# A change to a kernel

A Trainium2 kernel in raw Bass. Each change is traced through the code before it is run; then its result is given, and at the end why.

## The inputs

From the reference program:

~~~python
kernel_name = 'mk_decoder_preln_d4_seqx_r8_b63dd3'
~~~

The reference program's inputs, by name, type and shape:

~~~text
x: float32 [8, 128, 128]
ctx_1024: float32 [8, 128, 128]
mask_Bx1xSxS2_ik1: int32 [8, 1, 128, 128]
L0_attn_Wi: float32 [128, 128]
L0_attn_Wf: float32 [128, 128]
L0_attn_Wg: float32 [128, 128]
L0_attn_Wo: float32 [128, 128]
L0_attn_ni: float32 [128]
L0_attn_nf: float32 [128]
L0_attn_ng: float32 [128]
L0_attn_no: float32 [128]
L0_attn_nout: float32 [128]
L0_xattn_Wq: float32 [128, 128]
L0_xattn_Wk: float32 [128, 128]
L0_xattn_Wv: float32 [128, 128]
L0_xattn_Wo: float32 [128, 128]
L0_xattn_q_norm_w: float32 [8]
L0_xattn_k_norm_w: float32 [8]
L0_ffn_Wg: float32 [128, 8]
L0_ffn_bg: float32 [8]
L0_ffn_We: float32 [8, 128, 128]
L0_ffn_be: float32 [8, 128]
L1_attn_WQ: float32 [128, 128]
L1_attn_WK: float32 [128, 128]
L1_attn_WV: float32 [128, 128]
L1_attn_WO: float32 [128, 128]
L1_xattn_Wq: float32 [128, 128]
L1_xattn_bq: float32 [128]
L1_xattn_Wkv: float32 [128, 256]
L1_xattn_bkv: float32 [256]
L1_xattn_Wo: float32 [128, 128]
L1_xattn_bo: float32 [128]
L1_ffn_Wg: float32 [128, 6]
L1_ffn_bg: float32 [6]
L1_ffn_W1: float32 [6, 128, 256]
L1_ffn_b1: float32 [6, 256]
L1_ffn_W2: float32 [6, 256, 128]
L1_ffn_b2: float32 [6, 128]
L2_attn_Wq: float32 [128, 128]
L2_attn_Wk: float32 [128, 128]
L2_attn_Wv: float32 [128, 128]
L2_attn_Wo: float32 [128, 128]
L2_attn_omega: float32 [128, 64]
L2_attn_W1: float32 [128, 512]
L2_attn_b1: float32 [512]
L2_attn_W2: float32 [512, 128]
L2_attn_b2: float32 [128]
L2_attn_gamma: float32 [128]
L2_attn_beta: float32 [128]
L2_xattn_Wq: float32 [128, 128]
L2_xattn_bq: float32 [128]
L2_xattn_Wk: float32 [128, 128]
L2_xattn_bk: float32 [128]
L2_xattn_Wv: float32 [128, 128]
L2_xattn_bv: float32 [128]
L2_xattn_Wo: float32 [128, 128]
L2_xattn_bo: float32 [128]
L2_ffn_gate_w: float32 [16, 128]
L2_ffn_w_gate: float32 [16, 128, 64]
L2_ffn_w_up: float32 [16, 128, 64]
L2_ffn_w_down: float32 [16, 64, 128]
L2_ffn_sw_gate: float32 [128, 64]
L2_ffn_sw_up: float32 [128, 64]
L2_ffn_sw_down: float32 [64, 128]
L3_attn_W_KQV: float32 [384, 128]
L3_attn_W_O: float32 [128, 128]
L3_xattn_Wk: float32 [128, 128]
L3_xattn_Wv: float32 [128, 128]
L3_xattn_bv: float32 [128]
L3_xattn_Wq: float32 [128, 128]
L3_xattn_bq: float32 [128]
L3_xattn_Wo: float32 [128, 128]
L3_xattn_bo: float32 [128]
L3_ffn_routing_token: float32 [128]
L3_ffn_light_gamma: float32 [128]
L3_ffn_light_w1: float32 [128, 64]
L3_ffn_light_b1: float32 [64]
L3_ffn_light_w2: float32 [64, 128]
L3_ffn_light_b2: float32 [128]
L3_ffn_heavy_gamma: float32 [128]
L3_ffn_heavy_w1: float32 [128, 512]
L3_ffn_heavy_b1: float32 [512]
L3_ffn_heavy_w2: float32 [512, 128]
L3_ffn_heavy_b2: float32 [128]
~~~

## The kernel

This version passes the check below. Parts that the changes do not touch are left out, as marked.

~~~python
from contextlib import ExitStack
import numpy as np
import concourse.bass as bass
from concourse import mybir
F32 = mybir.dt.float32
BF16 = mybir.dt.bfloat16
I32 = mybir.dt.int32
ALU = mybir.AluOpType
ACT = mybir.ActivationFunctionType
AX = mybir.AxisListType
P = 128
B = 8
GB = 4
GROUPS = B // GB
W4 = GB * P
H = 16
HD = P // H
HG = 4
VW = 32
E0, E1, E2, K2 = 8, 6, 16, 8
HID1 = 256
HE2 = 64
MH, MD = 2, 64
MAGIC = 12582912.0
NEG = -1.0e30
LAYERS = ["pre", "L0a", "L0x", "L0f", "L1a", "L1x", "L1f", "L2a", "L2x", "L2f", "L3a", "L3x", "L3f"]
DESCENT = 50
ROUND = 6
PICKED = float(min(128 * 9 // 8, P))
STAGES = len(LAYERS) - 1
EVEN_FIRST = np.concatenate([np.arange(h * HD, (h + 1) * HD) for h in [*range(0, H, 2), *range(1, H, 2)]])
# ... lines 32 to 48 left out
ROWS = [("ni", P), ("nf", P), ("ng", P), ("nout", P), ("no", P), ("qn", HD), ("kn", HD), ("bg0", E0), ("bg1", E1),
        ("L1x_bv", P), ("L1x_bo", P), ("L2a_b2", P), ("L2x_bv", P), ("L2x_bo", P), ("L3x_bv", P), ("L3x_bo", P),
        ("L3f_lb2", P), ("L3f_hb2", P), ("L3f_rt", P)]
COLS = [("L1x_bq", 1), ("L1x_bk", 1), ("L2x_bq", 1), ("L2x_bk", 1), ("L3x_bq", 1), ("L1f_b1", 2 * E1),
        ("L2a_b1", 4), ("gamma", 1), ("beta", 1), ("L3f_lg", 1), ("L3f_lb1", 1), ("L3f_hg", 1), ("L3f_hb1", 4)]
CONSTS = [("ident", P), ("heads", HG), ("heads_x", HG), ("c0", HD), ("s0", HD), ("c3", HD), ("s3", HD), ("keepT", P), ("tri", E0 * E0), ("ident3", E2)]
BCONSTS = [("identb", P), ("causalb", P), ("alibi", H * P)]
def offsets(plan):
    at, out = 0, {}
    for name, n in plan:
        out[name] = (at, n)
        at += n
    return out, at
WPLAN = weight_plan()
WOFF, NW = offsets([x for v in WPLAN.values() for x in v])
ROFF, NR = offsets(ROWS)
COFF, NC = offsets(COLS)
KOFF, NK = offsets(CONSTS)
BOFF, NB = offsets(BCONSTS)
def weave(*programs):
    at = [next(p, None) for p in programs]
    while any(a is not None for a in at):
        i = min((a, i) for i, a in enumerate(at) if a is not None)[1]
        at[i] = next(programs[i], None)
def build(nc, x_d, ctx_d, mask_d, w_d, r_d, c_d, k_d, b_d, out_d, marks):
    stack = ExitStack()
    known = dict(marks)
    def sb(name, shape, dt=F32):
        return stack.enter_context(nc.sbuf_tensor(name, shape, dt))
# ... lines 78 to 104 left out
            def own(name, shape, dt=F32):
                return sb(f"{name}{g}", shape, dt)
# ... lines 107 to 144 left out
    ps = stack.enter_context(nc.psum_tensor("ps", [P, 8 * 512], F32))
    def banks_of(g):
        def bank(i, n=1):
            return ps[:, (4 * g + i) * 512:(4 * g + i + n) * 512]
        return bank
    all_banks = ps[:, :].rearrange("p (b c) -> p b c", c=512)
    def pair(g, half):
        return all_banks[:, 4 * g + 2 * half:4 * g + 2 * half + 2, :]
    def heads_of(pr2):
        return pr2.rearrange("p i (j k) -> p i j k", j=HG)
    def w(name, rows=P):
        at, n = WOFF[name]
        return wt[0:rows, at:at + n]
    def row(name, rows=P):
        at, n = ROFF[name]
        return rowt[0:rows, at:at + n]
    def col(name, i=0, rows=P):
        return colt[0:rows, COFF[name][0] + i:COFF[name][0] + i + 1]
    def const(name):
        at, n = KOFF[name]
        return kt[:, at:at + n]
    def four(t):
        return t.rearrange("p (b d) -> p b d", b=GB)
    ident = const("ident")
    def bconst(name):
        at, n = BOFF[name]
        return bt[:, at:at + n]
    identb = bconst("identb")
    causalb = bconst("causalb")
    alibi = bconst("alibi").rearrange("p (h k) -> p h k", k=P)
    loaded = {n: stack.enter_context(nc.semaphore(f"loaded_{n}"))
              for n in list(WPLAN) + ["rows", "consts", "alibi", "x0", "x1", "ctx0", "ctx1", "mask0", "mask1"]}
    stored = stack.enter_context(nc.semaphore("stored"))
    descent = stack.enter_context(nc.semaphore("descent_step"))
    semaphores = {f"pre_{e}": stack.enter_context(nc.semaphore(f"pre_{e}")) for e in ("tensor", "vector", "gpsimd")}
    semaphores |= {f"{l}_{e}{g}": stack.enter_context(nc.semaphore(f"{l}_{e}{g}"))
                   for l in LAYERS[1:] for e in ("tensor", "vector", "scalar", "gpsimd") for g in range(GROUPS)}
    class Steps:
        def __init__(self, who, group=None):
            self.who, self.group, self.count = who, group, {}
        def begin(self, layer):
            self.layer = layer
            self.sem = f"{layer}_{self.who}" + ("" if self.group is None else str(self.group))
        def step(self, name=None):
            n = self.count[self.sem] = self.count.get(self.sem, 0) + 1
            if name is not None:
                marks[self.group, f"{self.layer}.{name}"] = (self.sem, n)
            return semaphores[self.sem], 1
        def at(self, name, group=None):
            g = None if name.startswith("pre.") else self.group if group is None else group
            sem, n = known.get((g, name), ("pre_vector", 1))
            return semaphores[sem], n
        def last(self, back=0):
            return semaphores[self.sem], self.count[self.sem] - back
    def beat(turn, k=0):
        return 30 + 10 * turn + k
    BEHIND = {"L0f": 5.5, "L1x": 4.5, "L1f": 10.5, "L2x": 4.5, "L2f": 5.5, "L3x": 4.5}
    def ahead(n, l, k):
        return n - 1, (35 + k / 10 if l == "L2x" else beat(2 * GB + 1, k))
    SCALES = {l: (float(P if l == "L2x" else HD) ** -0.5,) * 2 for l in ("L0x", "L1a", "L2x", "L3a")}
    SCALES["L1x"] = (float(HD) ** -0.5, 0.5)
    UNITS = 2 * GB
    HH = H // 2
    LEAD = 3
    LAST_BIAS = {"L1x": "L1x_bo", "L2a": "L2a_b2", "L2x": "L2x_bo", "L3x": "L3x_bo", "L3f": "L3f_lb2"}
    def keys_of(t, b):
        return t.KT[:, b * P:(b + 1) * P].unsqueeze(1).to_broadcast([P, HG, P])
    def own_head(l):
        return const("heads_x" if l == "L1x" else "heads").unsqueeze(2).to_broadcast([P, HG, P])
# ... lines 214 to 216 left out
        def load_weights(l):
            at = WOFF[WPLAN[l][0][0]][0]
            n = sum(c for _, c in WPLAN[l])
            sp.dma_start(wt[:, at:at + n], w_d[:, at:at + n]).then_inc(loaded[l], 16)
# ... lines 221 to 242 left out
    def _(pool):
# ... lines 244 to 255 left out
        def program(g):
            s, t = Steps("gpsimd", g), tiles[g]
            def rsqrt(out, src, name):
                pool.wait_ge(*s.at(f"{s.layer}.{name}"))
                pool.tensor_tensor(out, src, negh[:, :], ALU.pow).then_inc(*s.step(name + "_r"))
            def spread_keys(n, l):
                first = 0 if l in ("L1x", "L2x") else 1
                for b in range(first, GB):
# ... lines 264 to 267 left out
                    if b == first:
                        pool.wait_ge(*s.at(f"{l}.KT"))
                        if l == "L0x":
                            for other in range(GROUPS):
                                pool.wait_ge(*s.at("L0x.qrot", other))
                        if first == 0:
                            pool.wait_ge(*s.at(f"{l}.xn"))
                    if b >= 2:
                        pool.wait_ge(*s.at(f"{l}.S{b - 2}"))
# ... lines 277 to 279 left out
            def add_bias(n, phase, l):
                if l in LAST_BIAS:
                    yield n, phase
                    pool.wait_ge(*s.at(f"{l}.xn"))
                    pool.tensor_tensor(t.x[:, :, :], t.x[:, :, :], row(LAST_BIAS[l]).unsqueeze(1).to_broadcast([P, GB, P]), ALU.add)\
                        .then_inc(*s.step("xb"))
            for n, l in enumerate(LAYERS[1:STAGES + 1]):
# ... lines 287 to 304 left out
                if l == "L0f":
                    for e in range(2, E0, 2):
                        yield n, 22 + 4 * e
                        pool.wait_ge(*s.at(f"L0f.x{e}.{GB - 1}"))
                        if e > 2:
                            pool.wait_ge(*s.last())
                        pool.tensor_tensor(t.hid[:, 0, :], t.hid[:, 0, :], t.hid[:, e // 2, :], ALU.add).then_inc(*s.step(f"sum{e}"))
                if l in ("L2f", "L3f"):
                    yield n, 2
# ... lines 314 to 317 left out
    def _(pe):
        def mm(out, lhsT, rhs, start=True, stop=True, **k):
            return pe.matmul(out, lhsT, rhs, start=start, stop=stop, **k)
# ... lines 321 to 323 left out
        def program(g):
            s, t, bank = Steps("tensor", g), tiles[g], banks_of(g)
            x, xn, xnT, ctxT, QT, KT, pr, PT, hid = t.x, t.xn, t.xnT, t.ctxT, t.QT, t.KT, t.pr, t.PT, t.hid
            def seq(bk, b):
                return bank(bk)[:, b * P:(b + 1) * P]
            def turn_rows(bk, src, name):
                for b in range(GB):
                    ins = pe.transpose(seq(bk, b), src[:, b, :], ident)
                ins.then_inc(*s.step(name))
            def project_rows(bk, srcT, weight, name):
                for b in range(GB):
                    ins = mm(seq(bk, b), srcT[:, b * P:(b + 1) * P], weight)
                ins.then_inc(*s.step(name))
            def project_cols(bk, srcT, weight, name):
                mm(bank(bk), weight, srcT[:, :]).then_inc(*s.step(name))
            def attend(n, l):
                def masked(b, r):
                    out = bank(r)
                    if l == "L1x":
                        mm(out, identb, alibi[:, HG * r:HG * r + HG, :], stop=False)
                    else:
                        mask = t.dmask[:, b, :] if l == "L2x" else causalb
                        mm(out, identb, mask.unsqueeze(1).to_broadcast([P, HG, P]), stop=False)
                def scores(b):
                    pe.wait_ge(*s.at(f"{l}.keys{b}"))
                    for i in range(GB):
                        r = 32 * i
                        ins = mm(bank(i), QT[r:r + 32, b * P:(b + 1) * P], t.KTm[r:r + 32, b % 2, :, :], start=False, tile_position=(r, 0))
                    ins.then_inc(*s.step(f"S{b}"))
                def turned(u):
                    pe.wait_ge(*s.at(f"{l}.sub{u}"))
                    for j in range(HH):
                        ins = pe.transpose(heads_of(pair(g, u % 2))[:, j // HG, j % HG, :], pr[:, (u % 2) * HH + j, :], ident)
                    ins.then_inc(*s.step(f"T{u}"))
                def weighted(u):
                    b, half = divmod(u, 2)
                    pe.wait_ge(*s.at(f"{l}.exp{u}"))
                    for j in range(HH):
                        at = 32 * (j % HG)
                        ins = mm(bank(2 * half)[at:at + 32, j // HG * P:(j // HG + 1) * P], t.vaug[:, b, HH * half + j, :], PT[:, half * HH + j, :],
                                 tile_position=(0, at))
                    ins.then_inc(*s.step(f"O{u}"))
                def back(b):
                    for i in range(GB):
                        ins = pe.transpose(seq((b + 1) % GB, i), t.ot[b][:, i * P:(i + 1) * P], ident)
                    ins.then_inc(*s.step(f"OR{b}"))
# ... lines 370 to 408 left out
                    yield n, beat(2 * GB + 1, 2)
                pe.wait_ge(*s.at(f"{l}.OT{UNITS - 1}"))
                back(1)
                back(GB - 1)
            def out_proj(n, l, weight):
                yield n, (beat(2 * GB - 1, 8) if g == 0 else 130)
                pe.wait_ge(*s.at(f"{l}.co{GB - 1}"))
                turn_rows(3 * g, t.co, "coTp")
                yield n, (beat(2 * GB + 1, 1) if g == 0 else 131)
                pe.wait_ge(*s.at(f"{l}.coT"))
                project_rows(3 - 3 * g, t.coT, weight, "y")
            def gates(bk, weight, n):
                for b in range(GB):
                    ins = mm(bank(bk)[:, b * n:(b + 1) * n], xnT[:, b * P:(b + 1) * P], weight)
                ins.then_inc(*s.step("lg"))
            def turn_keys():
                pe.wait_ge(*s.at("L0a.x"))
                pe.wait_ge(*s.at("L0x.krot"))
                turn_rows(1, t.td, "KTp")
            def turn_gates(n, l, k, phase):
                yield n, phase
                pe.wait_ge(*s.at(f"{l}.gw"))
                for b in range(GB):
                    ins = pe.transpose(bank(3)[0:k, b * P:(b + 1) * P], t.gw[:, b, 0:k], ident)
                ins.then_inc(*s.step("gwTp"))
            def gate_bias(n, l, k, bias, phase):
                yield n, phase
                pe.wait_ge(*s.at(f"{l}.gwT"))
                for b in range(GB):
                    ins = mm(seq(3, b), t.gwTT[0:k, b * P:(b + 1) * P], bias)
                ins.then_inc(*s.step("gb"))
            for n, l in enumerate(LAYERS[1:STAGES + 1]):
# ... lines 441 to 457 left out
                        for h in range(MH):
                            r = slice(MD * h, MD * h + MD)
                            ins = mm(seq(h, m), w(f"L2a_w{'qk'[m]}")[r, :], w("L2a_om")[r, :], tile_position=(MD * h, 0))
                    ins.then_inc(*s.step("zwp"))
                if l not in ("L0a", "L3f"):
                    yield n, (BEHIND[l] if g and l in BEHIND else 2)
                    pe.wait_ge(*s.at(f"{l}.xn"))
                    turn_rows(3, xn, "xnTp")
                if l == "L0a":
                    yield n, 2
                    pe.wait_ge(loaded[f"ctx{g}"], 16)
                    turn_rows(3, t.cin, "cTp")
                    yield n, 4
                    pe.wait_ge(*s.at("L0a.q3"))
                    pe.wait_ge(*s.at("L0a.q3a"))
# ... lines 473 to 488 left out
                    if g == GROUPS - 1:
                        yield n, 7
                        pe.wait_ge(*p.at("pre.gwn"))
                        pe.transpose(bank(3)[:, 0:E2], gwn[:, :], ident[0:E2, 0:E2]).then_inc(*p.step("gwTp"))
                    yield n, 12.5
                    pe.wait_ge(*s.at("L0a.ctxT"))
                    if g == 0:
                        pe.wait_ge(loaded["L0x"], 16)
                    pe.wait_ge(*s.at("L0a.ms1"))
                    project_rows(2, ctxT, w("L0x_wk"), "k")
# ... lines 499 to 509 left out
                if l in ("L0x", "L3a"):
# ... lines 511 to 514 left out
                        project_rows(1, xnT, w("L3a_wk"), "k")
                        project_rows(2, xnT, w("L3a_wv"), "v")
                    if l == "L0x" and g == 0:
                        yield n, 6
                        turn_keys()
                    yield n, 8
                    pe.wait_ge(*s.at(f"{l}.qrot"))
                    turn_rows(0, t.tc, "QTp")
                    if l == "L3a":
                        pe.wait_ge(*s.at("L3a.krot"))
                        turn_rows(1, t.td, "KTp")
                    elif g == GROUPS - 1:
                        turn_keys()
                    yield n, 20
                    yield from attend(n, l)
                    yield from out_proj(n, l, w(f"{l}_wo"))
                if l == "L1a":
                    yield n, 4
                    pe.wait_ge(*s.at("L1a.xnT"))
                    project_cols(0, xnT, w("L1a_wq"), "q")
                    project_cols(1, xnT, w("L1a_wk"), "k")
# ... lines 536 to 542 left out
                if l == "L0f":
                    yield n, 4
                    pe.wait_ge(*s.at("L0f.xnT"))
                    gates(3, w("L0f_wg"), E0)
                    for e in range(E0):
                        yield n, (5 if e < 3 else 10 + 4 * e)
                        if e >= 3:
                            pe.wait_ge(*s.at(f"L0f.x{e - 3}.{GB - 1}"))
                        for b in range(GB):
                            ins = mm(seq(e % 3, b), xnT[:, b * P:(b + 1) * P], w("L0f_we")[:, e * P:(e + 1) * P])
# ... lines 553 to 557 left out
                if l == "L1f":
                    yield n, 4
                    pe.wait_ge(*s.at("L1f.xnT"))
                    gates(3, w("L1f_wg"), E1)
                    def hidden(e):
                        for c in range(2):
                            k = 2 * e + c
                            if k >= 2:
                                pe.wait_ge(*s.at(f"L1f.h{k - 2}"))
                            mm(bank(c), w("L1f_w1")[:, k * P:(k + 1) * P], xnT[:, :]).then_inc(*s.step(f"a{k}"))
                    yield n, 10
                    hidden(0)
                    for e in range(E1):
# ... lines 571 to 576 left out
                        yield n, 22 + 4 * e
                        pe.wait_ge(*s.at(f"L1f.h{2 * e + 1}"))
                        if e:
                            pe.wait_ge(*s.at(f"L1f.x{e - 1}.{GB - 1}"))
                        for b in range(GB):
                            for c in range(2):
# ... lines 583 to 585 left out
                if l == "L2a":
                    def features(m, b):
                        return bank(2 * m, 2)[:, MH * b * P:MH * (b + 1) * P]
# ... lines 589 to 613 left out
                    for h in range(MH):
                        pe.wait_ge(*s.at(f"L2a.Am{h}"))
                        for b in range(GB):
                            ins = mm(bank(h)[:, b * (MD + 1):(b + 1) * (MD + 1)], pr[:, GB * h + b, :], t.vv[:, b, h, :])
                        ins.then_inc(*s.step(f"O{h}"))
                    yield n, (22, 24.5)[g]
                    pe.wait_ge(*s.at("L2a.co3"))
                    turn_rows(2, t.co, "coTp")
                    yield n, (22.7, 26)[g]
                    pe.wait_ge(*s.at("L2a.coT"))
                    project_rows(3, t.coT, w("L2a_wo"), "y")
                    yield n, (25, 30)[g]
                    pe.wait_ge(*s.at("L2a.hn"))
                    turn_rows(2, t.tc, "hTp")
                    yield n, (28, 34)[g]
                    pe.wait_ge(*s.at("L2a.hT"))
# ... lines 630 to 637 left out
                if l == "L2f":
                    yield n, 4
                    pe.wait_ge(*s.at("L2f.xnT"))
                    gates(3, gwT[:, :], E2)
                    def gate_up(c):
                        if c:
                            pe.wait_ge(*s.at(f"L2f.mul{c - 1}"))
                        r = P if c < 8 else HE2
                        mm(bank(0)[0:r, :], w("L2f_wg")[:, c * P:(c + 1) * P] if c < 8 else w("L2f_sg"), xnT[:, :]).then_inc(*s.step(f"g{c}"))
                        mm(bank(1)[0:r, :], w("L2f_wu")[:, c * P:(c + 1) * P] if c < 8 else w("L2f_su"), xnT[:, :]).then_inc(*s.step(f"u{c}"))
                    for c in range(LEAD):
                        yield n, 5 + 4 * c
                        gate_up(c)
                    yield n, 16
                    pe.wait_ge(*s.at("L2f.gws"))
                    gwsTp = bank(2).bitcast(BF16)
                    for b in range(GB):
                        ins = pe.transpose(gwsTp[0:3 * E2, b * P:(b + 1) * P], t.gws[:, b, :, :].rearrange("p s e -> p (s e)"), identb)
                    ins.then_inc(*s.step("gwsTp"))
                    yield n, 18
                    pe.wait_ge(*s.at("L2f.gwsT"))
                    for c in range(10):
                        yield n, 20 + 4 * c
                        if c < 8:
                            if c:
                                pe.wait_ge(*s.at(f"L2f.act{c - 1}"))
                            mm(bank(2), pairs[:, c * P:(c + 1) * P], t.gwsT[:, :]).then_inc(*s.step(f"spread{c}"))
                        if c >= 1:
                            d = c - 1
                            r = P if d < 8 else HE2
                            pe.wait_ge(*s.at(f"L2f.act{d}" if d < 8 else "L2f.mul8"))
                            for b in range(GB):
                                ins = mm(seq(3, b), hid[0:r, d % 4, b * P:(b + 1) * P],
# ... lines 671 to 675 left out
                if l == "L3x":
                    yield n, 4
                    pe.wait_ge(*s.at("L3x.xnT"))
                    project_cols(0, xnT, w("L3x_wq"), "q")
                    yield n, 6
                    pe.wait_ge(*s.at("L3x.QT"))
                    pe.wait_ge(*s.at("L3x.KT"))
                    for b in range(GB):
                        ins = mm(seq(3, b), QT[:, b * P:(b + 1) * P], KT[:, b * P:(b + 1) * P])
                    ins.then_inc(*s.step("S"))
                    yield n, 10
                    pe.wait_ge(*s.at("L3x.p"))
                    turn_rows(0, pr, "Tp")
                    yield n, 12
                    pe.wait_ge(*s.at("L3x.V"))
                    pe.wait_ge(*s.at("L3x.PT"))
                    for b in range(GB):
                        ins = mm(seq(1, b), t.tc[:, b, :], PT[:, b, :])
                    ins.then_inc(*s.step("O"))
                    yield n, 14
                    pe.wait_ge(*s.at("L3x.coT"))
                    project_rows(2, t.coT, w("L3x_wo"), "y")
                if l == "L3f":
                    if g == GROUPS - 1:
                        yield n, 3
                        pe.wait_ge(*s.at("L3f.rs", 0))
                        pe.wait_ge(*s.at("L3f.rs"))
                        pe.transpose(bank(2)[0:B, 0:P], rt_s[:, :], ident).then_inc(*s.step("sT"))
                    yield n, 4
                    pe.wait_ge(*s.at("L3f.xr"))
# ... lines 706 to 725 left out
                    for b in range(GB):
                        if g == GROUPS - 1 and b == 2:
                            pe.wait_ge(*s.at("L3f.f"))
                            pe.transpose(banks_of(0)(3)[:, 0:B], rt_e[:, :], ident[0:B, 0:B]).then_inc(*s.step("fT"))
                        for c in range(4):
                            ins = mm(seq(2, b), hid[:, c, b * P:(b + 1) * P], w("L3f_hw2")[:, c * P:(c + 1) * P], start=False,
# ... lines 732 to 735 left out
    def _(act):
# ... lines 737 to 740 left out
        def program(g):
            s, t, bank = Steps("scalar", g), tiles[g], banks_of(g)
            QT, KT, pr, PT, hid, tc = t.QT, t.KT, t.pr, t.PT, t.hid, t.tc
            def read(out, src, need, name):
                act.wait_ge(*s.at(f"{s.layer}.{need}"))
                act.activation(out, src, ACT.Copy).then_inc(*s.step(name))
            def rounded(k, name):
                act.wait_ge(*s.at(f"L0a.{name}_s"))
                for i in range(k - k // 3, k):
                    act.activation(t.ta[:, i, :], t.ta[:, i, :], ACT.Identity, scale=t.s12b[:, i:i + 1], bias=magic[:, 0:1]).then_inc(*s.step(name + "a"))
            def logarithm(m, need):
                part = slice(m * GB * H, (m + 1) * GB * H)
                act.wait_ge(*s.at(need))
                act.activation(t.y2[:, part], t.v2[:, part], ACT.Ln, bias=tiny[:, 0:1], scale=1.0 / HD).then_inc(*s.step("log"))
            def inverse_root(m, name):
                part = slice(m * GB * H, (m + 1) * GB * H)
                act.wait_ge(*s.last())
                act.activation(t.y2[:, part], t.y2[:, part], ACT.Exp, scale=-0.5).then_inc(*s.step(name))
            def values():
                act.wait_ge(*s.at(f"{s.layer}.v"))
                V = bank(2).rearrange("p (b h d) -> p b h d", b=GB, h=H)
                act.activation(t.vaug[:, :, :, 0:HD], V, ACT.Copy).then_inc(*s.step("vaug"))
            def attend(n, l):
                def exponentials(u):
                    half = u % 2
                    act.wait_ge(*s.at(f"{l}.T{u}"))
                    if u >= 2:
                        act.wait_ge(*s.at(f"{l}.O{u - 2}"))
                    act.activation(PT[:, half * HH:(half + 1) * HH, :].rearrange("p (i j) k -> p i j k", i=2), heads_of(pair(g, half)),
                                   ACT.Exp, scale=SCALES[l][half]).then_inc(*s.step(f"exp{u}"))
                def weighted_out(u):
                    b, half = divmod(u, 2)
                    read(t.ot[b][:, 2 * half * P:2 * (half + 1) * P], bank(2 * half)[:, 0:2 * P], f"O{u}", f"OT{u}")
                for b in range(GB):
                    turn = 2 * b + g
                    yield n, beat(turn - 1, 5)
                    exponentials(2 * b)
                    yield n, beat(turn, 0)
                    exponentials(2 * b + 1)
                    weighted_out(2 * b)
                    weighted_out(2 * b + 1)
                yield n, (beat(2 * GB - 1, 8) if g == 0 else 130)
                read(t.coT[:, :], bank(3 * g), "coTp", "coT")
            for n, l in enumerate(LAYERS[1:STAGES + 1]):
# ... lines 785 to 802 left out
                if l == "L2a" and g == 0:
                    yield n, 0.5
                    act.wait_ge(*s.at("L2a.zwp"))
                    act.activation(zw[:, :].rearrange("p (m h k) -> p m h k", m=2, h=MH),
                                   bank(0, MH).rearrange("p (h c) -> p h c", h=MH)[:, :, 0:2 * P].rearrange("p h (m k) -> p m h k", m=2), ACT.Copy, scale=float(MD) ** -0.25).then_inc(*s.step("zw"))
                yield n, ((7.85 if l == "L1f" else BEHIND[l]) if g and l in BEHIND else 2)
                if l not in ("L0a", "L3f"):
                    read(t.xnT[:, :], bank(3), "xnTp", "xnT")
                if l == "L0a":
# ... lines 812 to 820 left out
                    for b in range(GB):
                        act.activation(tc[:, b, :], bank(1)[:, b * P:(b + 1) * P], ACT.Exp, scale=t.ndeq[:, b:b + 1]).then_inc(*s.step("ef"))
                    yield n, 8
                    act.wait_ge(*s.at("L0a.u"))
                    act.activation(t.tb, four(bank(0)), ACT.Square).then_inc(*s.step("i2"))
                    act.activation(t.ta[:, GB:2 * GB, :], t.td[:, :, :], ACT.Square).then_inc(*s.step("u2"))
                    yield n, 9
# ... lines 828 to 830 left out
                    act.wait_ge(*s.last())
                    act.activation(tc[:, :, :], tc[:, :, :], ACT.Exp, scale=-float(P)).then_inc(*s.step("f128"))
                    yield n, 12.5
                    act.wait_ge(*s.at("L0a.k"))
                    act.activation(t.ta[:, GB:2 * GB, :], four(bank(2)), ACT.Square).then_inc(*s.step("ksq"))
                    read(t.td[:, :, :], four(bank(2)), "k", "kraw")
                    yield n, 13
# ... lines 838 to 973 left out
    def _(dve):
        def wide(v, n=P):
            return v.unsqueeze(2).to_broadcast([P, v.shape[1], n])
        def over(v, n=GB):
            return v.unsqueeze(1).to_broadcast([P, n, v.shape[1]])
# ... lines 979 to 1016 left out
        def program(g):
# ... lines 1018 to 1020 left out
            def variance(src, eps, name):
                for b in range(GB):
                    dve.bn_stats(t.st[:, b, :], src[:, b, :]).then_inc(*s.step())
                for b in range(GB):
                    dve.wait_ge(*s.last(GB - 1))
                    dve.bn_aggr(t.mv[:, b, :], t.st[:, b, :]).then_inc(*s.step())
                dve.wait_ge(*s.last())
                dve.tensor_scalar(t.ve[:, :], t.mv[:, :, 1], eps, None, ALU.add).then_inc(*s.step(name))
            def square_norm(mul, add, op):
                dve.wait_ge(*s.at(f"{s.layer}.var_r"))
                dve.tensor_tensor(s4[:, 0:GB], t.rs[:, :], t.rs[:, :], ALU.mult).then_inc(*s.step())
                dve.wait_ge(*s.last())
                dve.tensor_tensor(s4[:, 0:GB], s4[:, 0:GB], t.mv[:, :, 1], ALU.mult).then_inc(*s.step())
                dve.wait_ge(*s.last())
                dve.tensor_scalar(s4[:, 0:GB], s4[:, 0:GB], mul, add, ALU.mult, op).then_inc(*s.step("ms"))
            def squares(src):
                for b in range(GB):
                    dve.scalar_tensor_tensor(tb[:, b, :], src[:, b, :], 1.0, src[:, b, :], ALU.mult, ALU.mult,
                                             accum_out=s4[:, b:b + 1]).then_inc(*s.step())
                dve.wait_ge(*s.last())
            def mean_square(src, eps, name):
                squares(src)
                dve.tensor_scalar(s4[:, 0:GB], s4[:, 0:GB], 1.0 / P, eps, ALU.mult, ALU.add).then_inc(*s.step(name))
            def by_rms(dst, src, weight=None):
                for b in range(GB):
                    if weight is None:
                        dve.tensor_scalar(dst[:, b, :], src[:, b, :], s4b[:, b:b + 1], None, ALU.mult).then_inc(*s.step())
                    else:
                        dve.scalar_tensor_tensor(dst[:, b, :], src[:, b, :], s4b[:, b:b + 1], row(weight), ALU.mult, ALU.mult).then_inc(*s.step())
                dve.wait_ge(*s.last())
            def rounded(k, name):
                for i in range(k - k // 3):
                    dve.tensor_scalar(ta[:, i, :], ta[:, i, :], s12b[:, i:i + 1], MAGIC, ALU.mult, ALU.add).then_inc(*s.step(name))
            def scale_of(k, factor, name):
                dve.wait_ge(*s.last())
                dve.tensor_scalar(s12[:, 0:k], s12[:, 0:k], 1e-5, None, ALU.max).then_inc(*s.step())
                dve.wait_ge(*s.last())
                dve.reciprocal(s12b[:, 0:k], s12[:, 0:k]).then_inc(*s.step())
                dve.wait_ge(*s.last())
                every = s12b[:, 0:k].rearrange("p (j b) -> p j b", b=GB)
                dve.scalar_tensor_tensor(every, every, 127.0, over(factor, k // GB), ALU.mult, ALU.mult).then_inc(*s.step(name + "_s"))
                dve.wait_ge(*s.last())
                rounded(k, name)
            def mean_of_heads(m, name):
                part = t.v2[:, m * GB * H:(m + 1) * GB * H]
                dve.tensor_reduce(part, ta[:, m * GB:m * GB + GB, :].rearrange("p b (h d) -> p (b h) d", h=H), AX.X, ALU.add).then_inc(*s.step(name))
            def rotate(v, cos, sin, out, name, swap):
                h = GB * H
                tmp = ta[:, 8:12, :].rearrange("p b (h d) -> p (b h) d", h=H)
                o = out[:, :, :].rearrange("p b (h d) -> p (b h) d", h=H)
                dve.tensor_tensor(o, v, cos.unsqueeze(1).to_broadcast([P, h, HD]), ALU.mult).then_inc(*s.step())
                one, two = (slice(0, HD // 2), slice(HD // 2, HD)) if swap == "half" else (slice(0, HD, 2), slice(1, HD, 2))
                for a, b in ((one, two), (two, one)):
                    dve.tensor_tensor(tmp[:, :, a], v[:, :, b], sin[:, a].unsqueeze(1).to_broadcast([P, h, HD // 2]), ALU.mult).then_inc(*s.step())
                dve.wait_ge(*s.last())
                dve.tensor_tensor(out[:, :, :], out[:, :, :], ta[:, 8:12, :], ALU.add).then_inc(*s.step(name))
                dve.wait_ge(*s.last())
            def first_keys(l):
                dve.wait_ge(*s.at(f"{l}.KT"))
                dve.tensor_tensor(t.KTm[:, 0, :, :], keys_of(t, 0), own_head(l), ALU.mult).then_inc(*s.step("keys0"))
            def attend(n, l):
                def normal():
                    dve.wait_ge(*s.at(f"{l}.OR1"))
                    O = all_banks[:, 4 * g + 1:4 * g + GB, :].rearrange("p b (h d) -> p b h d", h=H)
                    dve.reciprocal(t.rc3[:, :, :], O[:, :, :, HD]).then_inc(*s.step())
                    dve.wait_ge(*s.last())
                    dve.tensor_tensor(t.co[:, 0:GB - 1, :].rearrange("p b (h d) -> p b h d", h=H), O[:, :, :, 0:HD],
                                      t.rc3[:, :, :].unsqueeze(3).to_broadcast([P, GB - 1, H, HD]), ALU.mult).then_inc(*s.step(f"co{GB - 2}"))
                def normal_last():
                    dve.wait_ge(*s.at(f"{l}.OR{GB - 1}"))
                    O = bank(0).rearrange("p (h d) -> p h d", h=H)
                    dve.reciprocal(t.rc[:, :], O[:, :, HD]).then_inc(*s.step())
                    dve.wait_ge(*s.last())
                    dve.tensor_tensor(t.co[:, GB - 1, :].rearrange("p (h d) -> p h d", h=H), O[:, :, 0:HD],
                                      wide(t.rc[:, :], HD), ALU.mult).then_inc(*s.step(f"co{GB - 1}"))
                if l in ("L1a", "L3a"):
                    yield n, 19
                    first_keys(l)
                if l in ("L1x", "L2x"):
                    yield (ahead(n, l, 6) if g == 0 and l in BEHIND else (n, 3))
                    dve.wait_ge(*s.at(f"{l}.v"))
                    dve.tensor_tensor(t.vaug[:, :, :, 0:HD], bank(2).rearrange("p (b h d) -> p b h d", b=GB, h=H),
                                      row(f"{l}_bv").rearrange("p (h d) -> p h d", h=H).unsqueeze(1).to_broadcast([P, GB, H, HD]), ALU.add)\
                       .then_inc(*s.step("vaug"))
                for u in range(UNITS):
                    b, half = divmod(u, 2)
                    yield n, beat(2 * b + g, 1 + half)
                    S, top = heads_of(pair(g, half)), t.mx[:, half, :].rearrange("p (i j) -> p i j", i=2)
                    dve.wait_ge(*s.at(f"{l}.S{b}"))
                    dve.tensor_reduce(top, S, AX.X, ALU.max).then_inc(*s.step())
                    if u >= 2:
                        dve.wait_ge(*s.at(f"{l}.T{u - 2}"))
                    dve.wait_ge(*s.last())
                    dve.tensor_tensor(pr[:, half * HH:(half + 1) * HH, :].rearrange("p (i j) k -> p i j k", i=2), S,
                                      top.unsqueeze(3).to_broadcast([P, 2, HG, P]), ALU.subtract).then_inc(*s.step(f"sub{u}"))
                yield n, beat(2 * GB + (-1, 1)[g], 3)
                normal()
                yield n, beat(2 * GB + (-1, 1)[g], 4)
                normal_last()
            def add(n, l, bk, need="y", name="x", phase=200):
                yield n, phase
                dve.wait_ge(*s.at(f"{l}.{need}"))
                if l in LAST_BIAS:
                    dve.wait_ge(*s.at(f"{l}.xb"))
                dve.tensor_tensor(x[:, :, :], four(bank(bk)), x[:, :, :], ALU.add).then_inc(*s.step(name))
                dve.wait_ge(*s.last())
            def top2(n, l, k, bias):
                yield n, 6
                dve.wait_ge(*s.at(f"{l}.lg"))
                L = lg[:, :, 0:k]
# ... lines 1131 to 1160 left out
            def mix(n, l, experts, banks, phase):
                for e in experts:
# ... lines 1163 to 1168 left out
                    if e == experts[len(experts) // 2 - 1]:
                        yield n, phase(e) + 1
                        dve.wait_ge(*s.last())
                        dve.wait_ge(*s.at(f"{l}.gb"))
                        dve.tensor_tensor(x[:, :, :], four(bank(3)), x[:, :, :], ALU.add).then_inc(*s.step())
                        dve.wait_ge(*s.last())
                dve.wait_ge(*s.last())
                if l == "L0f":
                    yield n, 199
                    dve.wait_ge(*s.at(f"L0f.sum{E0 - 2}"))
                    dve.tensor_tensor(x[:, :, :], four(t.hid[:, 0, :]), x[:, :, :], ALU.add).then_inc(*s.step())
                    dve.wait_ge(*s.last())
            for n, l in enumerate(LAYERS[1:STAGES + 1]):
                s.begin(l)
                early = g == 0 and l in BEHIND
                yield (ahead(n, l, 1) if early else (n, 0))
                if l == "L0a":
                    dve.wait_ge(loaded[f"x{g}"], 16)
                variance(x, 1e-5, "var")
                yield (ahead(n, l, 5) if early else (n, 1))
                dve.wait_ge(*s.at(f"{l}.var_r"))
                for b in range(GB):
                    dve.tensor_scalar(xn[:, b, :], x[:, b, :], t.mv[:, b, 0:1], t.rs[:, b:b + 1], ALU.subtract, ALU.mult).then_inc(*s.step("xn"))
                if l == "L0a":
                    yield n, 2
# ... lines 1194 to 1197 left out
                    for j, nm in enumerate(("ni", "nf", "ng")):
                        dve.tensor_tensor(ta[:, j * GB:(j + 1) * GB, :], xn[:, :, :], over(row(nm)), ALU.mult).then_inc(*s.step())
                    dve.wait_ge(*s.last())
                    dve.tensor_reduce(s12[:, 0:12], ta, AX.X, ALU.max, apply_absolute_value=True).then_inc(*s.step())
# ... lines 1202 to 1221 left out
                    I = four(bank(0))
# ... lines 1223 to 1246 left out
                    def variance_of(total, eps, name):
                        dve.wait_ge(*s.last())
                        dve.tensor_tensor(var, f, f, ALU.mult).then_inc(*s.step())
                        dve.wait_ge(*s.last())
                        dve.scalar_tensor_tensor(var, var, 1.0 / P, total, ALU.mult, ALU.mult).then_inc(*s.step())
                        dve.wait_ge(*s.last())
                        dve.tensor_scalar(var, var, eps, None, ALU.add).then_inc(*s.step(name))
# ... lines 1254 to 1285 left out
                    def rotate_keys():
                        raw = ta[:, GB:2 * GB, :].rearrange("p b (h d) -> p (b h) d", h=H)
                        dve.wait_ge(*s.at("L0x.kroot"))
                        dve.tensor_tensor(raw, td[:, :, :].rearrange("p b (h d) -> p (b h) d", h=H),
                                          wide(t.y2[:, GB * H:2 * GB * H], HD), ALU.mult).then_inc(*s.step())
                        dve.wait_ge(*s.last())
                        rotate(raw, cw[1][:, :], sw[1][:, :], td, "krot", "half")
# ... lines 1293 to 1323 left out
                if l == "L2a":
                    def feature(m):
                        dve.wait_ge(*s.at(f"L2a.ze{m}"))
                        dve.tensor_scalar(pr[:, 8 * m:8 * m + 8, :], pr[:, 8 * m:8 * m + 8, :], float(P) ** -0.5, 1e-6, ALU.mult, ALU.add).then_inc(*s.step(f"phi{m}"))
                    for m in range(2):
                        yield n, 7 + 2 * g + m + (1 if g == 1 and m == 1 else 0)
                        dve.wait_ge(*s.at(f"L2a.z{m}"))
                        Z = bank(2 * m, 2).rearrange("p (h k) -> p h k", k=P)
# ... lines 1332 to 1344 left out
                    O = bank(0, MH).rearrange("p (h c) -> p h c", h=MH)[:, :, 0:GB * (MD + 1)].rearrange("p h (b d) -> p h b d", b=GB)
# ... lines 1346 to 1370 left out
                    def times_up(c):
                        r = P if c < 8 else HE2
                        dve.wait_ge(*s.at(f"L2f.silu{c}"))
                        dve.wait_ge(*s.at(f"L2f.u{c}"))
                        if c >= 4:
                            dve.wait_ge(*s.at(f"L2f.down{c - 4}"))
                        dve.tensor_tensor(hid[0:r, c % 4, :], bank(1)[0:r, :], hid[0:r, 4 + c % 2, :], ALU.mult)\
                           .then_inc(*s.step(f"mul{c}"))
# ... lines 1379 to 1417 left out
                if l == "L3x":
# ... lines 1419 to 1423 left out
                    S = four(bank(3))
                    dve.tensor_reduce(s4[:, 0:GB], S, AX.X, ALU.max).then_inc(*s.step())
                    dve.wait_ge(*s.last())
                    dve.tensor_tensor(pr[:, 0:GB, :], S, wide(s4[:, 0:GB]), ALU.subtract).then_inc(*s.step("sub"))
# ... lines 1428 to 1481 left out
def constants():
    f = np.float32
    k = np.zeros((P, NK), f)
    def put(name, v):
        k[:, KOFF[name][0]:KOFF[name][0] + KOFF[name][1]] = v
# ... lines 1487 to 1506 left out
    put("tri", np.tile((e[None, :] < e[:, None]).astype(f).reshape(1, -1), (P, 1)))
    bf = mybir.dt.np(BF16)
    kb = np.zeros((P, NB), bf)
    def putb(name, v):
        kb[:, BOFF[name][0]:BOFF[name][0] + BOFF[name][1]] = v
# ... lines 1512 to 1521 left out
    def put(name, v):
        at, n = WOFF[name]
        w[0:v.shape[0], at:at + n] = v
# ... lines 1525 to 1573 left out
        at, n = COFF[name]
# ... lines 1575 to 1577 left out
def kernel(**inputs):
# ... lines 1579 to 1585 left out
    marks = {}
    for _ in range(2):
        nc = _bacc.Bacc("TRN2", target_bir_lowering=False, num_devices=1)
        args = [nc.dram_tensor("in_" + n, v.shape, mybir.dt.from_np(v.dtype), kind="ExternalInput").ap() for n, v in arrays.items()]
        out = nc.dram_tensor("out_0", (B, P, P), F32, kind="ExternalOutput").ap()
# ... lines 1591 to 1594 left out
~~~

## The check

Each version is built for the chip and then run in the instruction-level simulator with its race detector on. The run must end, and the outputs must be finite and agree with the reference within bounds. A version can fail by a data race, a semaphore race, a deadlock, NaN or inf, wrong values, a read of memory that it has not written, or a refusal by the build. The simulator fills memory that was never written with NaN and refuses most reads of bytes that still belong to an earlier tile.

## Change 1, to the kernel above

~~~diff
--- before.py
+++ after.py
@@ -334,6 +334,12 @@
                 for b in range(GB):
                     ins = mm(seq(bk, b), srcT[:, b * P:(b + 1) * P], weight)
                 ins.then_inc(*s.step(name))
+            def filler(k, out):
+                for _ in range(k):
+                    mm(out, identb, identb.unsqueeze(1).to_broadcast([P, HG, P]))
+            def filler_behind(name, k, out, group=None):
+                pe.wait_ge(*s.at(name, group))
+                filler(k, out)
             def project_cols(bk, srcT, weight, name):
                 mm(bank(bk), weight, srcT[:, :]).then_inc(*s.step(name))
             def attend(n, l):
@@ -352,13 +358,18 @@
                     ins.then_inc(*s.step(f"S{b}"))
                 def turned(u):
                     pe.wait_ge(*s.at(f"{l}.sub{u}"))
-                    for j in range(HH):
-                        ins = pe.transpose(heads_of(pair(g, u % 2))[:, j // HG, j % HG, :], pr[:, (u % 2) * HH + j, :], ident)
-                    ins.then_inc(*s.step(f"T{u}"))
+                    for i in range(2):
+                        for j in range(HG):
+                            ins = pe.transpose(heads_of(pair(g, u % 2))[:, i, j, :], pr[:, (u % 2) * HH + HG * i + j, :], ident)
+                        if i or u % 2:
+                            ins.then_inc(*s.step(f"T{u}.{i}"))
                 def weighted(u):
                     b, half = divmod(u, 2)
-                    pe.wait_ge(*s.at(f"{l}.exp{u}"))
                     for j in range(HH):
+                        if half and j == 0:
+                            pe.wait_ge(*s.at(f"{l}.exp{u}.0"))
+                        if j == half * HG:
+                            pe.wait_ge(*s.at(f"{l}.exp{u}.1"))
                         at = 32 * (j % HG)
                         ins = mm(bank(2 * half)[at:at + 32, j // HG * P:(j // HG + 1) * P], t.vaug[:, b, HH * half + j, :], PT[:, half * HH + j, :],
                                  tile_position=(0, at))
@@ -412,9 +423,13 @@
                 back(GB - 1)
             def out_proj(n, l, weight):
                 yield n, (beat(2 * GB - 1, 8) if g == 0 else 130)
+                if g == GROUPS - 1:
+                    filler(8 if LAYERS[n + 2] in ("L0f", "L1f", "L2f") else 3, banks_of(0)(0))
                 pe.wait_ge(*s.at(f"{l}.co{GB - 1}"))
                 turn_rows(3 * g, t.co, "coTp")
                 yield n, (beat(2 * GB + 1, 1) if g == 0 else 131)
+                if g == GROUPS - 1:
+                    filler(2, banks_of(0)(0))
                 pe.wait_ge(*s.at(f"{l}.coT"))
                 project_rows(3 - 3 * g, t.coT, weight, "y")
             def gates(bk, weight, n):
@@ -461,8 +476,14 @@
                     ins.then_inc(*s.step("zwp"))
                 if l not in ("L0a", "L3f"):
                     yield n, (BEHIND[l] if g and l in BEHIND else 2)
+                    if g == 0 and l in ("L0x", "L1a", "L2a", "L3a"):
+                        filler_behind(f"{LAYERS[n]}.x", 5, bank(3))
+                        filler_behind(f"{l}.var", 4, bank(3))
+                        filler_behind(f"{l}.var_r", 4, bank(3))
                     pe.wait_ge(*s.at(f"{l}.xn"))
                     turn_rows(3, xn, "xnTp")
+                    if l in ("L0f", "L1f", "L2f", "L3x"):
+                        filler(2, bank(0))
                 if l == "L0a":
                     yield n, 2
                     pe.wait_ge(loaded[f"ctx{g}"], 16)
@@ -518,12 +539,19 @@
                         yield n, 6
                         turn_keys()
                     yield n, 8
+                    if l == "L0x":
+                        if g == 0:
+                            filler_behind("L0x.qv", 5, bank(3))
+                            filler_behind("L0x.qraw", 5, bank(3))
+                        else:
+                            filler(5, bank(3))
                     pe.wait_ge(*s.at(f"{l}.qrot"))
                     turn_rows(0, t.tc, "QTp")
                     if l == "L3a":
                         pe.wait_ge(*s.at("L3a.krot"))
                         turn_rows(1, t.td, "KTp")
                     elif g == GROUPS - 1:
+                        filler(6, bank(3))
                         turn_keys()
                     yield n, 20
                     yield from attend(n, l)
@@ -617,9 +645,12 @@
                             ins = mm(bank(h)[:, b * (MD + 1):(b + 1) * (MD + 1)], pr[:, GB * h + b, :], t.vv[:, b, h, :])
                         ins.then_inc(*s.step(f"O{h}"))
                     yield n, (22, 24.5)[g]
+                    if g:
+                        filler(4, bank(3))
                     pe.wait_ge(*s.at("L2a.co3"))
                     turn_rows(2, t.co, "coTp")
                     yield n, (22.7, 26)[g]
+                    filler(2, bank(3))
                     pe.wait_ge(*s.at("L2a.coT"))
                     project_rows(3, t.coT, w("L2a_wo"), "y")
                     yield n, (25, 30)[g]
@@ -647,6 +678,8 @@
                         mm(bank(1)[0:r, :], w("L2f_wu")[:, c * P:(c + 1) * P] if c < 8 else w("L2f_su"), xnT[:, :]).then_inc(*s.step(f"u{c}"))
                     for c in range(LEAD):
                         yield n, 5 + 4 * c
+                        if c == 2 and g == 0:
+                            filler(7, bank(2))
                         gate_up(c)
                     yield n, 16
                     pe.wait_ge(*s.at("L2f.gws"))
@@ -684,6 +717,9 @@
                         ins = mm(seq(3, b), QT[:, b * P:(b + 1) * P], KT[:, b * P:(b + 1) * P])
                     ins.then_inc(*s.step("S"))
                     yield n, 10
+                    if g == 0:
+                        filler_behind("L3x.sub", 4, bank(0))
+                        filler_behind("L3x.exp", 4, bank(0))
                     pe.wait_ge(*s.at("L3x.p"))
                     turn_rows(0, pr, "Tp")
                     yield n, 12
@@ -696,6 +732,13 @@
                     pe.wait_ge(*s.at("L3x.coT"))
                     project_rows(2, t.coT, w("L3x_wo"), "y")
                 if l == "L3f":
+                    if g == 0:
+                        yield n, 2
+                        filler_behind("L3x.x", 4, bank(3))
+                        filler_behind("L3f.var", 5, bank(3))
+                        filler_behind("L3f.var_r", 5, bank(3))
+                        filler_behind("L3f.xn", 5, bank(3))
+                        filler_behind("L3f.ms", 5, bank(3))
                     if g == GROUPS - 1:
                         yield n, 3
                         pe.wait_ge(*s.at("L3f.rs", 0))
@@ -1109,7 +1152,7 @@
                     dve.wait_ge(*s.at(f"{l}.S{b}"))
                     dve.tensor_reduce(top, S, AX.X, ALU.max).then_inc(*s.step())
                     if u >= 2:
-                        dve.wait_ge(*s.at(f"{l}.T{u - 2}"))
+                        dve.wait_ge(*s.at(f"{l}.T{u - 2}.1"))
                     dve.wait_ge(*s.last())
                     dve.tensor_tensor(pr[:, half * HH:(half + 1) * HH, :].rearrange("p (i j) k -> p i j k", i=2), S,
                                       top.unsqueeze(3).to_broadcast([P, 2, HG, P]), ALU.subtract).then_inc(*s.step(f"sub{u}"))
@@ -1173,10 +1216,12 @@
                         dve.tensor_tensor(x[:, :, :], four(bank(3)), x[:, :, :], ALU.add).then_inc(*s.step())
                         dve.wait_ge(*s.last())
                 dve.wait_ge(*s.last())
+                if l == "L1f":
+                    marks[g, "L1f.x"] = marks[g, f"L1f.x{E1 - 1}.{GB - 1}"]
                 if l == "L0f":
                     yield n, 199
                     dve.wait_ge(*s.at(f"L0f.sum{E0 - 2}"))
-                    dve.tensor_tensor(x[:, :, :], four(t.hid[:, 0, :]), x[:, :, :], ALU.add).then_inc(*s.step())
+                    dve.tensor_tensor(x[:, :, :], four(t.hid[:, 0, :]), x[:, :, :], ALU.add).then_inc(*s.step("x"))
                     dve.wait_ge(*s.last())
             for n, l in enumerate(LAYERS[1:STAGES + 1]):
                 s.begin(l)
~~~

### Trace

1. Hunks in order.
- New `filler(k, out)` and `filler_behind`: k matmuls of `identb` against a 4 x 128 broadcast, into a full PSUM bank, with no increment.
- `turned(u)`: the single mark `T{u}` goes; `T{u}.{i}` comes, stepped when `i or u % 2`.
- `weighted(u)`: the wait on `exp{u}` becomes waits on `exp{u}.0` (odd u) and `exp{u}.1`.
- `out_proj`: fillers for g = 1 into `banks_of(0)(0)`.
- Layer start: fillers on bank 3 of g = 0, and on bank 0 after `xnTp` in L0f, L1f, L2f, L3x.
- L0x: fillers on bank 3 around `qrot`. L2a: bank 3. L2f: bank 2. L3x: bank 0. L3f: bank 3.
- DVE attend: waits on `T{u - 2}.1`.
- DVE `mix`: alias mark `L1f.x`; L0f's last add gets the name `x`.

2. Is the filler operand legal? `identb` is bf16 [128,128]; the moving operand is [P, 4, 128] bf16, 512 columns; the output is 512 fp32, exactly one 2 KiB bank. `start=True` clears that bank's bits, as the Trainium skill's PSUM page states, so only an open group in the same bank would be hurt. Legal in shape.

3. How do names resolve? `at` does `sem, n = known.get((g, name), ("pre_vector", 1))`. `known` is a copy of the marks of the previous build, and `kernel` builds twice. A name never stepped raises nothing in this line: it becomes a wait for `pre_vector >= 1`, which is met early in the program. So each renamed mark needs its producer and its consumers to agree.

4. Producer of T, L0x, g = 0. u = 0: i = 0 gives no step, because `i or u % 2` is 0; i = 1 steps `L0x.T0.1`. u = 1: steps `L0x.T1.0` and `L0x.T1.1`. u = 7: `T7.0` and `T7.1`. The plain name `L0x.T0` is no longer stepped by the printed `turned`.

5. Consumers of T. DVE: `T{u - 2}.1` for u = 2 finds `T0.1`, for u = 7 finds `T5.1`; both exist, and the last transpose of u closes reuse of `pr`. The other consumer is ScalarE's `exponentials(u)`, which the diff does not touch: `act.wait_ge(*s.at(f"{l}.T{u}"))`. Looking up (0, "L0x.T0") finds no mark, so the wait becomes `pre_vector >= 1`. The same holds for u = 1 to 7, both groups, and L0x, L1a, L1x, L2x, L3a.

6. Producer and consumer of exp. ScalarE still ends with `.then_inc(*s.step(f"exp{u}"))`, one ACTIVATE over both banks. TensorE now asks for `L0x.exp0.1` at j = 0 (half = 0, `half * HG` = 0), and for u = 1 `exp1.0` at j = 0 and `exp1.1` at j = 4. None of these is stepped by the printed ScalarE code; all become `pre_vector >= 1`. The broken pairing exists in both directions.

7. Does another wait still order ScalarE behind the transposes? `exponentials(0)` for L0x has just the fallback wait, since `if u >= 2` does not apply. It reads `heads_of(pair(g, 0))`, banks 0 and 1 of group 0. TensorE writes those banks with `masked`, `scores(0)` and then `turned(0)`, which waits on `sub0` from VectorE. The preceding ScalarE work in L0x (the `xnT` read, logs and roots, key and query copies) comes before `keys0` and `S0` in dependency, and nothing printed makes ScalarE wait for `S0`, `sub0` or `T0`. Lines 785 to 802 and 838 to 973 are left out, but the attend body between its `yield`s is printed and has no further wait. A copy that waits on `QTp` or `KTp` could lie before it; that would still be earlier than the score matmuls and transposes.

8. What happens then? With ScalarE's queue free, it issues the Exp on banks 0 and 1 while TensorE writes scores or transposes there and VectorE reduces them. The skill's PSUM page says two engines on one bank and quadrant collide, and that semaphores must separate them. Here TensorE's transpose write and ScalarE's read of the same bytes have no ordering edge.

9. Later trips: for u = 2 ScalarE also waits on `O0`, stepped by `weighted(0)`. That follows `turned(0)` in TensorE's order, but `T2` is not covered by it. For u = 7 `O5` does not cover `T7`. The race is repeated. On TensorE's side `weighted(0)` reads `PT[:, 0:8, :]` with no wait for the Exp that writes it: a second unordered pair, in SBUF. The unordered PSUM access comes earlier in the chain.

10. Could this be a hang instead? The fallback waits are all satisfied once `pre_vector` reaches 1; `exp` and `O` counts still step. No wait gets a value beyond what is incremented, and no cycle appears.

11. Remaining places, briefly.
- `LAYERS[n]` in the layer start: L0x has n = 1, so `L0a.x`; L1a has n = 3, so `L0f.x`, now named on the last add; L2a has n = 6, so `L1f.x`, aliased to `L1f.x5.3`; L3a has n = 9, so `L2f.x`, whose producer is in left-out lines.
- `LAYERS[n + 2]` reaches index 11 for L3a, within 13 entries.
- `out_proj` of g = 1 writes group 0's bank 0 at 130; TensorE passed group 0's `coT` wait at 121, and ScalarE's read of bank 0 ended with it. Closed.
- Bank 0 after `xnTp`: group 1's `y` lay there, but `xn` depends on the `x` add that read it. Closed.
- L3x bank 0: `q` was read before `QT`, which TensorE waited for. Closed.
- L3f bank 3: `L3x.sub` read S there before `p`. Closed.
- L2a bank 3 and L2f bank 2 depend partly on left-out readers; not judged.

12. Weighing: the renamed `T{u}` and `exp{u}` marks lack their ScalarE half, and the silent fallback drops both orderings in every attention layer. The fault met first should be ScalarE's Exp on PSUM banks 0 and 1 of L0x, unordered with TensorE's writes, which the race detector is expected to report. Wrong values rank behind it.

Verdict before the run: it fails with a data race (chance of passing: 3 in 100).

### Result

The version failed with a data race.

~~~text
PsumBankConflict: PSUM bank conflict (core 0): Activation READ(ps) and the earlier PE WRITE(ps) both use PSUM bank 0, partitions 0-31, and nothing orders them: the earlier instruction is PE instruction #160 and engine Activation is only synchronized with PE instructions through #156.
Prior Instruction I-484 :  PE Matmult wait:S[L0x_scalar0]>=9 out=[dt.float32@ps_set:[[4096, 128], [1, 512]]] in=[dt.bfloat16@bt_set+128:[[2304, 128], [0, 4], [1, 128]], dt.bfloat16@bt_set:[[2304, 128], [1, 128]]] start_tensor_calc=True stop_tensor_calc=False tile_size=(128, 128) tile_position=(0, 0) 
Current Instruction I-3945 : ACT Activation wait:S[pre_vector]>=1 out=[dt.float32@big0_set+2048:[[4096, 128], [1, 1024]]] in=[dt.float32@ps_set:[[4096, 128], [1, 1024]], 0, 0.3535533905932738, 0] func=ActivationFunctionType.Exp  update:S[L0x_scalar0]++1
~~~

## Trying a fix

Steps 5 to 7 found it. Activation waits `pre_vector` >= 1 because `T0` has no mark; scale 0.3535533905932738 is `HD ** -0.5`. PE #160 is `masked` writing causal scores to bank 0; ordering stops at #156. ScalarE must wait on and signal the split marks.

~~~diff
--- before.py
+++ after.py
@@ -807,9 +807,16 @@
                 def exponentials(u):
                     half = u % 2
-                    act.wait_ge(*s.at(f"{l}.T{u}"))
                     if u >= 2:
                         act.wait_ge(*s.at(f"{l}.O{u - 2}"))
-                    act.activation(PT[:, half * HH:(half + 1) * HH, :].rearrange("p (i j) k -> p i j k", i=2), heads_of(pair(g, half)),
-                                   ACT.Exp, scale=SCALES[l][half]).then_inc(*s.step(f"exp{u}"))
+                    if half:
+                        for i in range(2):
+                            at = HH + HG * i
+                            act.wait_ge(*s.at(f"{l}.T{u}.{i}"))
+                            act.activation(PT[:, at:at + HG, :], heads_of(pair(g, half))[:, i, :, :],
+                                           ACT.Exp, scale=SCALES[l][half]).then_inc(*s.step(f"exp{u}.{i}"))
+                    else:
+                        act.wait_ge(*s.at(f"{l}.T{u}.1"))
+                        act.activation(PT[:, 0:HH, :].rearrange("p (i j) k -> p i j k", i=2), heads_of(pair(g, half)),
+                                       ACT.Exp, scale=SCALES[l][half]).then_inc(*s.step(f"exp{u}.1"))
                 def weighted_out(u):
                     b, half = divmod(u, 2)
~~~

Even units keep one Exp behind `T{u}.1`; odd units get one per bank behind `T{u}.0` and `T{u}.1`. Each `exp` name that TensorE asks for is then stepped. On odd units, weighted sums of the first four heads write bank 2 while the second Exp reads bank 3, so they do not collide. The extra steps are counted by `Steps`. The remaining risk is a filler whose bank has a reader in left-out lines, hidden until now. Chance of passing: 85 in 100.

The patched version passed the check.

The pass confirms the repair, though the patched version was not run on a chip. The patch cures the fault: each Exp waits for its transposes, and `weighted` waits for the Exp. It keeps the per-bank split of odd units and gives nothing up. The first try's "causal scores" is inaccurate: `masked` writes `causalb` through `identb`, and `scores` adds to it later. No run tested a filler hunk alone.

## Why change 1 failed

The rule that decides the case is in the message and in the Trainium skill's PSUM page: two engines may not use one bank and quadrant unordered. Before the change, ScalarE's wait on `T{u}` and TensorE's wait on `exp{u}` protected these lines.

That page gives `PSUM_COLLISION` and wrong read data on trn2 when such accesses overlap. Even without overlap, the Exp could read banks before the transposes land, so a chip would be harmed (not run).

The trace in hindsight. Steps 3, 5 and 7 decided it, and they hold. Step 8 spoke of "scores or transposes"; the pair reported is the earlier `masked` write, which step 7's wider argument also covers. Step 7 leaned on left-out ScalarE lines, and the message settles that doubt for the reported pair. Step 9's second fault, `weighted` reading `PT` with no real wait, follows from the code but was not reported. The patched version does not have it, since ScalarE now steps `exp{u}.0` for odd u and `exp{u}.1` for every u. Step 2 is too narrow where it says that only an open group would be hurt: a filler also overwrites the 512 columns of its bank, so a finished result that is still unread would be lost. Step 11 looks for such readers. Step 12's "every attention layer" is too wide: the fault touches the five layers that step 5 lists, while `L3x` waits on its own marks `sub`, `exp` and `p`, and `L2a` on `Am{h}`. The pass also shows no checker objection to the fillers that step 11 left unjudged in L2a and L2f, or to those on bank 3 in L0x and at the layer starts, which it did not discuss.

To carry over. When a change renames or splits a mark that is looked up with a default, find every producer and every waiter on all engines, including those outside the diff, because an unmatched name here becomes a wait that is already met.
